# A change to a kernel

A Trainium2 kernel in Tile for eight cores. Each change is traced through the code before it is run; then its result is given, and at the end why.

## The inputs

From the reference program:

~~~python
kernel_name = 'mk_perceiver_d1_seqx_r2_522e7c'
~~~

The reference program's inputs, by name, type and shape, before any split over the cores:

~~~text
x: bfloat16 [1, 256, 512]
ctx_1024: bfloat16 [1, 25088, 512]
L0_xattn_Wq: bfloat16 [512, 512]
L0_xattn_Wk: bfloat16 [512, 512]
L0_xattn_Wv: bfloat16 [512, 512]
L0_xattn_gq: bfloat16 [32]
L0_xattn_bq: bfloat16 [32]
L0_xattn_gk: bfloat16 [32]
L0_xattn_bk: bfloat16 [32]
L0_xattn_Wp: bfloat16 [512, 512]
L0_xattn_bp: bfloat16 [512]
L0_attn_qkv_w: bfloat16 [512, 1536]
L0_attn_qkv_b: bfloat16 [1536]
L0_attn_out_w: bfloat16 [512, 512]
L0_attn_out_b: bfloat16 [512]
L0_ffn_ln_g: bfloat16 [512]
L0_ffn_ln_b: bfloat16 [512]
L0_ffn_router_w: bfloat16 [512, 8]
L0_ffn_up_W: bfloat16 [8, 512, 2048]
L0_ffn_up_b: bfloat16 [8, 2048]
L0_ffn_down_W: bfloat16 [8, 2048, 512]
L0_ffn_down_b: bfloat16 [8, 512]
L0_ffn_spec0_W: bfloat16 [2, 2048, 2048]
L0_ffn_spec0_b: bfloat16 [2, 2048]
L0_ffn_ln0_g: bfloat16 [2, 2048]
L0_ffn_ln0_b: bfloat16 [2, 2048]
L0_ffn_spec1a_W: bfloat16 [2, 2048, 1024]
L0_ffn_spec1a_b: bfloat16 [2, 1024]
L0_ffn_spec1b_W: bfloat16 [2, 1024, 2048]
L0_ffn_spec1b_b: bfloat16 [2, 2048]
L0_ffn_ln1_g: bfloat16 [2, 2048]
L0_ffn_ln1_b: bfloat16 [2, 2048]
L0_ffn_spec2_W: bfloat16 [2, 2048, 2048]
L0_ffn_spec2_b: bfloat16 [2, 2048]
~~~

## The kernel

This version passes the check below.

~~~python
from contextlib import ExitStack
import ml_dtypes
import numpy as np
import concourse.bass as bass
from concourse import mybir
BF = mybir.dt.bfloat16
F32 = mybir.dt.float32
I32 = mybir.dt.int32
ACT = mybir.ActivationFunctionType
OP = mybir.AluOpType
ALL = ("core_a", "core_b", "hbm")
GRP = [list(range(8))]
AX = mybir.AxisListType.X
def input_shard_spec():
    p = "L0_ffn_"
    s = {"ctx_1024": (None, ALL, None)}
    s[p + "up_W"] = (None, None, ALL)
    s[p + "up_b"] = (None, ALL)
    s[p + "down_W"] = (None, ALL, None)
    for n in ("spec0_W", "spec1a_W", "spec1b_W", "spec2_W"):
        s[p + n] = (None, None, ALL)
    for n in ("spec0_b", "ln0_g", "ln0_b", "spec1a_b", "spec1b_b", "ln1_g", "ln1_b", "spec2_b"):
        s[p + n] = (None, ALL)
    return s
def kernel(tc, ins, outs):
    nc = tc.nc
    V, S, P, G, D = nc.vector, nc.scalar, nc.tensor, nc.gpsimd, nc.sync
    pid = nc.sync.partition_id()
    f = lambda n: ins["L0_ffn_" + n]
    xa = lambda n: ins["L0_xattn_" + n]
    la = lambda n: ins["L0_attn_" + n]
    x, ctx, out = ins["x"], ins["ctx_1024"], outs[0]
    cen = np.zeros((128, 128), np.float32)
    for g in range(4):
        cen[32 * g:32 * g + 32, 32 * g:32 * g + 32] = np.eye(32) - 1 / 32
    msk = np.zeros((8, 128, 2, 32), np.float32)
    for c in range(8):
        for r in range(8):
            for h in range(2):
                for p in range(16):
                    msk[c, r * 16 + p, h] = (r * 32 + h * 16 + p) <= (c * 32 + np.arange(32))
    cst = np.concatenate([np.eye(128, dtype=np.float32), cen], 1).astype(ml_dtypes.bfloat16)
    cst_d = nc.inline_tensor(cst, name="cst_c")
    msk_d = nc.inline_tensor(msk.astype(ml_dtypes.bfloat16), name="msk_c")
    idf_d = nc.inline_tensor(np.eye(128, dtype=np.float32), name="idf_c")
    es = ExitStack()
    with es:
        W = es.enter_context(tc.sbuf_pool(name="persist", bufs=1))
        def T(shape, dt=BF, name=None):
            return W.tile(shape, dt, name=name)
        def rsqrt(pool, xin, yout, shape, iters, tag, flat=False):
            y = pool.tile(shape, F32, name=tag + "_y", tag=tag + "_y")
            t = pool.tile(shape, F32, name=tag + "_t", tag=tag + "_t")
            fl = (lambda a: a.rearrange("p a b -> p (a b)")) if flat else (lambda a: a)
            xin, yout, y, t = fl(xin), fl(yout), fl(y[:]), fl(t[:])
            V.tensor_scalar(y.bitcast(I32), xin.bitcast(I32), -0.5, float(0x5F3759DF), OP.mult, OP.add)
            for i in range(iters):
                V.scalar_tensor_tensor(t, y, -0.5, y, OP.mult, OP.mult)
                V.tensor_mul(t, t, xin)
                V.scalar_tensor_tensor(yout if i == iters - 1 else y, t, 1.5, y, OP.add, OP.mult)
        wpT = T([128, 4, 512], name="wpT")
        ones = T([128, 128], name="ones")
        xown = T([32, 512], name="xown")
        xTp = T([128, 4, 32], F32, name="xTp")
        cols = T([128, 80], F32, name="cols")
        dum = T([1, 1], F32, name="dum")
        cstt = T([128, 256], name="cstt")
        ident, cent = cstt[:, :128], cstt[:, 128:]
        gcol = T([128, 4], F32, name="gcol")
        gqs = T([128, 2], F32, name="gqs")
        qkvw = T([128, 4, 1536], name="qkvw")
        outw = T([128, 4, 512], name="outw")
        rw = T([128, 4, 8], name="rw")
        dnb = T([8, 512], name="dnb")
        vb = T([1, 512], name="vb")
        mask = T([128, 2, 32], name="mask")
        idf = T([128, 128], F32, name="idf")
        osb = T([128, 8, 4, 32], name="osb")
        oall = T([128, 8, 128], name="oall")
        ones5 = T([128, 128], name="ones5")
        mw = {n: T([128, 8 if n in ("up", "down") else 2, k, w], name=n) for n, k, w in
              (("up", 4, 256), ("spec1a", 16, 128), ("spec0", 16, 256), ("spec1b", 8, 256), ("spec2", 16, 256), ("down", 2, 512))}
        R = {}
        st1 = ExitStack()
        st1.enter_context(tc.manual_schedule(engines={mybir.EngineType.PE, mybir.EngineType.DVE, mybir.EngineType.Pool,
                                                      mybir.EngineType.Activation, mybir.EngineType.SP}))
        A = st1.enter_context(tc.sbuf_pool(name="s1", bufs=1))
        wkv = A.tile([128, 4, 2, 512], BF, name="wkv")
        qT = A.tile([128, 4, 256], BF, name="qT")
        ps0 = ExitStack()
        P0 = ps0.enter_context(tc.psum_pool(name="ps0", bufs=1))
        a0 = ExitStack()
        A0 = a0.enter_context(tc.sbuf_pool(name="s0", bufs=1))
        xn_ = A0.tile([128, 2, 512], BF, name="xnat")
        wk_n = A0.tile([128, 4, 512], BF, name="wk_n")
        wq_n = A0.tile([128, 4, 512], BF, name="wq_n", tag="wq_n", bufs=1)
        gr = A0.tile([4, 4, 32], BF, name="gr")
        rows = A.tile([80, 128], BF, name="rows")
        cT = [A.tile([128, 4, 512], BF, name="cT%d" % c, tag="cT%d" % c) for c in range(6)]
        cTs = A.tile([128, 4, 128], BF, name="cTs")
        warm = A0.tile([128, 512], BF, name="warm")
        V.memset(warm[:], 0.0)
        V.memset(ones[:], 1.0)
        S.activation(dum[:], ones[0:1, 0:1], ACT.Sigmoid)
        def load_chunk(c):
            D.dma_start_transpose(out=cT[c][:], in_=ctx[0, 512 * c:512 * c + 512])
        D.dma_start(out=xn_[:], in_=x[0].rearrange("(t p) c -> p t c", p=128))
        S.dma_start(out=cstt[:], in_=cst_d[:])
        D.dma_start(out=wq_n[:], in_=xa("Wq").rearrange("(o p) c -> p o c", p=128))
        S.dma_start(out=wk_n[:], in_=xa("Wk").rearrange("(o p) c -> p o c", p=128))
        load_chunk(0)
        for jp in range(2):
            D.dma_start_transpose(out=wkv[:, :, jp, 256:], in_=xa("Wv")[jp * 256:jp * 256 + 256])
        load_chunk(1)
        load_chunk(2)
        for i, n in enumerate(("gq", "bq", "gk", "bk")):
            S.dma_start(out=gr[i:i + 1], in_=xa(n).rearrange("(a b d) -> a b d", a=1, b=1).to_broadcast([1, 4, 32]))
        V.memset(ones5[:], 1.0 / 512)
        G.memset(cTs[:], 0.0)
        def mt(dt=F32, name="mt"):
            return P0.tile([128, 512] if dt == F32 else [128, 4, 128], dt, name=name, tag="mt", bufs=8)
        wps = mt(name="wps")
        for i in range(11):
            P.matmul(wps[:], lhsT=warm[:, :128], rhs=warm[:], start=True, stop=True)
        wqT = A0.tile([128, 4, 512], BF, name="wqT")
        def prep_w(nat, dst, v=lambda a: a):
            for c in range(4):
                ps = mt()
                for o in range(4):
                    P.matmul(ps[:, o * 128:o * 128 + 128], lhsT=nat[:, o, c * 128:c * 128 + 128], rhs=cent, start=True, stop=True)
                (V.tensor_copy if c % 2 else S.copy)(dst(c), v(ps[:]))
        xst = A0.tile([128, 2, 6], F32, name="xst")
        xmv = A0.tile([128, 2, 2], F32, name="xmv")
        xln = A0.tile([128, 2, 512], BF, name="xln")
        xlT = A0.tile([128, 4, 256], BF, name="xlT")
        for t in range(2):
            V.bn_stats(out=xst[:, t], in_=xn_[:, t])
        for t in range(2):
            V.bn_aggr(out=xmv[:, t], in_=xst[:, t])
        for t in range(2):
            V.tensor_scalar(xln[:, t], xn_[:, t], xmv[:, t, 0:1], None, OP.subtract)
        prep_w(wq_n, lambda c: wqT[:, c])
        for t in range(2):
            ps = mt(BF)
            for c in range(4):
                P.transpose(ps[:, c], xln[:, t, c * 128:c * 128 + 128], ident)
            V.tensor_copy(xlT[:, :, t * 128:t * 128 + 128], ps[:])
        ss4 = A0.tile([128, 4, 16], F32, name="ss4")
        sq4 = A0.tile([128, 4, 512], BF, name="sq4")
        r4 = A0.tile([128, 4, 16], F32, name="r4")
        n4 = A0.tile([128, 4, 512], BF, name="n4", tag="wq_n", bufs=1)
        def cTile(u):
            p, t = divmod(u, 25)
            return cTs[:] if t == 24 else cT[t // 4][:, :, (t % 4) * 128:(t % 4) * 128 + 128]
        def kv_mm(ps, u):
            for c in range(4):
                for g in range(4):
                    P.matmul(ps[32 * g:32 * g + 32], lhsT=cTile(u)[:, c, 32 * g:32 * g + 32], rhs=wkv[:, c, u // 25],
                             start=c == 0, stop=c == 3, tile_position=(0, 32 * g), skip_group_check=True)
        kvt = {}
        def kv_tile(a):
            kvt[a] = A.tile([128, 2, 512], BF, name="kv%d" % a, tag="kv", bufs=8)
            return kvt[a]
        kh_t = {}
        def khtile(a):
            kh_t[a] = A.tile([128, 4, 128], BF, name="kh%d" % a, tag="kh", bufs=5)
            return kh_t[a]
        h32 = lambda a: a.rearrange("p (h d) -> p h d", d=32)
        prep_w(wk_n, lambda c: wkv[:, c, :, :256], lambda a: a.rearrange("p (j n) -> p j n", j=2))
        p4 = []
        for t in range(2):
            ps = mt()
            for c in range(4):
                P.matmul(ps[:], lhsT=xlT[:, c, t * 128:t * 128 + 128], rhs=wqT[:, c], start=c == 0, stop=c == 3)
            S.activation(sq4[:, t], ps[:], ACT.Square)
            p4.append(ps)
        for a in (0, 2):
            ps = mt()
            for u in (a, a + 1):
                for c in range(4):
                    P.matmul(ps[:, (u - a) * 256:(u - a) * 256 + 256], lhsT=cTile(u)[:, c], rhs=wkv[:, c, 0, :256],
                             start=c == 0 and u == a, stop=c == 3, skip_group_check=True)
            S.activation(sq4[:, 2 + a // 2], ps[:], ACT.Square)
            p4.append(ps)
        for a in (0, 2):
            ps = mt()
            for u in (a, a + 1):
                for c in range(4):
                    P.matmul(ps[:, (u - a) * 256:(u - a) * 256 + 256], lhsT=cTile(u)[:, c], rhs=wkv[:, c, 0, 256:],
                             start=c == 0 and u == a, stop=c == 3, skip_group_check=True)
            S.copy(kv_tile(a)[:, :, 256:], ps[:].rearrange("p (u n) -> p u n", u=2))
        gps = mt(BF, "gps")
        P.transpose(gps[:, 0, :4], gr[:].rearrange("a b d -> a (b d)"), ident[:4, :4])
        def kv0(u):
            if u % 2 == 0:
                kv_tile(u)
            ps = mt()
            kv_mm(ps, u)
            S.copy(kvt[u - u % 2][:, u % 2], ps[:])
        kv0(4)
        kv0(5)
        xve = A0.tile([128, 2], F32, name="xve")
        V.tensor_scalar(xve[:], xmv[:, :, 1], 1e-5, 1e-5, OP.add, OP.mult)
        for h in range(2):
            V.tensor_reduce(out=ss4[:, 2 * h:2 * h + 2], in_=sq4[:, 2 * h:2 * h + 2].rearrange("p t (h d) -> p t h d", d=32), axis=AX, op=OP.add)
            if h == 0:
                for t in range(2):
                    V.tensor_scalar(ss4[:, t], ss4[:, t], 1 / 32, xve[:, t:t + 1], OP.mult, OP.add)
        V.tensor_scalar(ss4[:, 2:], ss4[:, 2:], 1 / 32, 1e-5, OP.mult, OP.add)
        rsqrt(A0, ss4[:], r4[:], [128, 4, 16], 2, "r4", flat=True)
        def mul4(t):
            V.tensor_tensor(out=h32(n4[:, t]), in0=h32(p4[t][:]), in1=r4[:, t].unsqueeze(2).to_broadcast([128, 16, 32]), op=OP.mult)
        def tr4(t):
            ps = mt(BF)
            for j in range(4):
                P.transpose(ps[:, j], n4[:, t, j * 128:j * 128 + 128], ident)
            return ps
        for t in (0, 1, 2):
            mul4(t)
        V.tensor_copy(gcol[:], gps[:, 0, :4])
        V.tensor_scalar(gqs[:], gcol[:, 0:2], 32 ** -0.5, None, OP.mult)
        gk, bk = gcol[:, 2:3], gcol[:, 3:4]
        for t in (0, 1, 2, 3):
            if t == 3:
                mul4(3)
            ps = tr4(t)
            if t < 2:
                V.tensor_scalar(qT[:, :, t * 128:t * 128 + 128], ps[:], gqs[:, 0:1], gqs[:, 1:2], OP.mult, OP.add)
            else:
                V.tensor_scalar(khtile(2 * t - 4)[:], ps[:], gk, bk, OP.mult, OP.add)
            if t == 2:
                kv0(6)
                kv0(7)
        ps0.close()
        a0.close()
        A1 = st1.enter_context(tc.sbuf_pool(name="s1b", bufs=1, reuse_waits="tile"))
        PS = st1.enter_context(tc.psum_pool(name="ps1", bufs=1, reuse_waits="tile"))
        def kv_step(u):
            if u % 2 == 0:
                kv_tile(u)
            ps = PS.tile([128, 512], F32, name="kvp", tag="kvp", bufs=1)
            kv_mm(ps, u)
            V.tensor_copy(kvt[u - u % 2][:, u % 2], ps[:])
        sq_t, ss_t, rs_t, kr_t = {}, {}, {}, {}
        def k_sq(a):
            sq_t[a] = A1.tile([128, 2, 256], BF, name="sq%d" % a, tag="sq", bufs=2)
            G.tensor_mul(sq_t[a][:], kvt[a][:, :, :256], kvt[a][:, :, :256])
        def k_red(a):
            s_ = a // 4
            if a % 4 == 0:
                ss_t[s_] = A1.tile([128, 2, 16], F32, name="ss%d" % s_, tag="ss", bufs=2)
                if a == 48:
                    V.memset(ss_t[s_][:], 32.0)
            V.tensor_reduce(out=ss_t[s_][:, (a // 2) % 2], in_=sq_t[a][:].rearrange("p u (h d) -> p (u h) d", d=32), axis=AX, op=OP.add)
        def newton_ops(s_):
            rs_t[s_] = A1.tile([128, 2, 16], BF, name="rs%d" % s_, tag="rs", bufs=2)
            y = A1.tile([128, 32], F32, name="ny", tag="ny", bufs=2)
            w = A1.tile([128, 32], F32, name="nu", tag="nu", bufs=2)
            fl = lambda a: a.rearrange("p a b -> p (a b)")
            x_, y_, u_, o_ = fl(ss_t[s_][:]), y[:], w[:], fl(rs_t[s_][:])
            ops = [lambda: V.tensor_scalar(x_, x_, 1 / 32, 1e-5, OP.mult, OP.add),
                   lambda: V.tensor_scalar(y_.bitcast(I32), x_.bitcast(I32), -0.5, float(0x5F3759DF), OP.mult, OP.add)]
            for i in range(2):
                ops += [lambda: V.scalar_tensor_tensor(u_, y_, -0.5, y_, OP.mult, OP.mult),
                        lambda: V.tensor_mul(u_, u_, x_),
                        lambda i=i: V.scalar_tensor_tensor(o_ if i else y_, u_, 1.5, y_, OP.add, OP.mult)]
            return ops
        def k_norm(a):
            kn = A1.tile([128, 2, 256], BF, name="kn%d" % a, tag="kn", bufs=3)
            r = rs_t[a // 4][:, (a // 2) % 2].rearrange("p (u h) -> p u h", u=2)
            for u in range(2):
                G.tensor_tensor(out=h32(kn[:, u]), in0=h32(kvt[a][:, u, :256]), in1=r[:, u].unsqueeze(2).to_broadcast([128, 8, 32]), op=OP.mult)
            kr_t[a] = A1.tile([128, 4, 128], BF, name="kr%d" % a, tag="kr", bufs=3)
            D.dma_start_transpose(out=kr_t[a][:], in_=kn[:].rearrange("p u n -> p (u n)"))
        def k_fin(a):
            V.tensor_scalar(khtile(a)[:], kr_t[a][:], gk, bk, OP.mult, OP.add)
        ats, ot = {}, {}
        def s_row(u):
            kh = kh_t[u - u % 2]
            X = [PS.tile([128, 2, 512], F32, name="sp", tag="sp", bufs=3) for _ in range(2)]
            for jj in range(2):
                for g in range(4):
                    r = slice(32 * g, 32 * g + 32)
                    P.matmul(X[g // 2][:, g % 2, jj * 256:jj * 256 + 256], lhsT=kh[r, 2 * (u % 2) + jj], rhs=qT[r, 2 * (u // 25) + jj],
                             start=True, stop=True, tile_position=(32 * g, 0))
            at = ats[u] = A1.tile([128, 4, 512], BF, name="at%d" % u, tag="at", bufs=4)
            for i in range(2):
                S.activation(at[:, 2 * i:2 * i + 2], X[i][:], ACT.Sigmoid)
        def av(u):
            jp, t = divmod(u, 25)
            if t == 0:
                ot[jp] = PS.tile([128, 2, 256], F32, name="OT%d" % jp, tag="OT", bufs=1)
            vv = kvt[u - u % 2]
            for jj in range(2):
                for g in range(4):
                    P.matmul(ot[jp][32 * g:32 * g + 32, jj], lhsT=vv[:, u % 2, 256 + (4 * jj + g) * 32:256 + (4 * jj + g) * 32 + 32],
                             rhs=ats[u][:, g, jj * 256:jj * 256 + 256], start=t == 0 and jj == 0, stop=t == 24,
                             tile_position=(0, 32 * g), skip_group_check=True)
            if t == 24:
                V.tensor_copy(osb[:, :, 2 * jp:2 * jp + 2].rearrange("p s j q -> p j s q"), ot[jp][:].rearrange("p j (s q) -> p j s q", s=8))
        def load_rest():
            n = 0
            yield lambda: D.dma_start(out=xown[:], in_=x[0, bass.ds(pid * 32, 32), :])
            for key, ap in (("bp", xa("bp").rearrange("(a p) -> a p", p=128)),
                            ("qkb", la("qkv_b")[0:1024].rearrange("(a p) -> a p", p=128)),
                            ("ob", la("out_b").rearrange("(a p) -> a p", p=128)),
                            ("lng", f("ln_g").rearrange("(a p) -> a p", p=128)),
                            ("lnb", f("ln_b").rearrange("(a p) -> a p", p=128)),
                            *[(k, f(k).rearrange("e (i p) -> (e i) p", p=128)) for k in
                              ("up_b", "spec0_b", "ln0_g", "ln0_b", "spec1a_b", "spec1b_b", "ln1_g", "ln1_b", "spec2_b")]):
                m = ap.shape[0]
                yield lambda n=n, m=m, ap=ap: D.dma_start(out=rows[n:n + m], in_=ap)
                R[key] = n
                n += m
            R["n"] = n
            yield lambda: D.dma_start(out=vb[:], in_=la("qkv_b")[1024:1536].rearrange("(a c) -> a c", a=1))
            yield lambda: D.dma_start(out=mask[:], in_=msk_d[bass.ds(pid, 1)].rearrange("a p h q -> (a p) h q"))
            yield lambda: D.dma_start(out=idf[:], in_=idf_d[:])
            yield lambda: D.dma_start(out=rw[:], in_=f("router_w").rearrange("(c p) e -> p c e", p=128))
            yield lambda: D.dma_start(out=dnb[:], in_=f("down_b")[:])
        def load_big():
            for h in range(2):
                yield lambda h=h: D.dma_start_transpose(out=wpT[:, :, 256 * h:256 * h + 256], in_=xa("Wp")[256 * h:256 * h + 256])
            for h in range(4):
                yield lambda h=h: D.dma_start(out=qkvw[:, h], in_=la("qkv_w")[128 * h:128 * h + 128])
            for h in range(2):
                yield lambda h=h: D.dma_start(out=outw[:, 2 * h:2 * h + 2], in_=la("out_w")[256 * h:256 * h + 256].rearrange("(c p) n -> p c n", p=128))
            for e in (1, 5, 0, 4, 2, 6, 3, 7):
                yield lambda e=e: D.dma_start(out=mw["up"][:, e], in_=f("up_W")[e].rearrange("(c p) n -> p c n", p=128))
            for n, h in (("spec1a", 2), ("spec0", 4), ("spec1b", 2), ("spec2", 4)):
                k = mw[n].shape[2] // h
                for e in range(2):
                    for i in range(h):
                        yield lambda n=n, e=e, i=i, k=k: D.dma_start(out=mw[n][:, e, i * k:i * k + k], in_=f(n + "_W")[e, i * k * 128:(i + 1) * k * 128].rearrange("(k p) n -> p k n", p=128))
            for e in (3, 7, 2, 0, 4, 6, 1, 5):
                yield lambda e=e: D.dma_start(out=mw["down"][:, e], in_=f("down_W")[e].rearrange("(i p) n -> p i n", p=128))
        loads, bigs = list(load_rest()), list(load_big())
        def next_load(q):
            if q:
                q.pop(0)()
        for a in (4, 6):
            k_sq(a)
        slot1 = [lambda: k_red(4), lambda: k_red(6)]
        nxt = 8
        nops = []
        for h in range(50):
            s_row(h)
            if h >= 2:
                av(h - 2)
            if h == 1:
                slot1 = newton_ops(1)
            if h % 4 == 3:
                nops = newton_ops((h + 5) // 4) if (h + 5) // 4 <= 12 else []
            mine, nops = nops[:4], nops[4:]
            for o in mine[:2]:
                o()
            for _ in range(2 if h < 2 else 1):
                if nxt < 50:
                    kv_step(nxt)
                    if nxt % 2:
                        k_sq(nxt - 1)
                    nxt += 1
            for o in mine[2:]:
                o()
            if h < 2:
                for o in slot1:
                    o()
            if h == 1:
                k_norm(4)
                k_norm(6)
            if h % 4 in (1, 2):
                a = h + 7 if h % 4 == 1 else h + 8
                if a < 50:
                    k_red(a)
            if h % 4 == 0 and h:
                for a in (h + 4, h + 6):
                    if a < 50:
                        k_norm(a)
            if h % 4 == 3:
                for a in (h + 1, h + 3):
                    if a < 50:
                        k_fin(a)
            if h in (0, 4, 8):
                load_chunk(3 + h // 4)
            if h == 5:
                D.dma_start_transpose(out=cTs[:, :, :64], in_=ctx[0, 3072:3136])
            if h >= 2:
                next_load(bigs)
                next_load(loads)
        while bigs:
            next_load(bigs)
        av(48)
        av(49)
        n = R["n"]
        ps = PS.tile([128, 4, 128], BF, name="rowps", tag="kvp", bufs=1)
        P.transpose(ps[:, 0, :n], rows[:n], ident[:n, :n])
        V.tensor_copy(cols[:, :n], ps[:, 0, :n])
        ps = PS.tile([128, 4, 128], BF, name="xops", tag="kvp", bufs=1)
        for c in range(4):
            P.transpose(ps[:, c, :32], xown[:, c * 128:c * 128 + 128], ident[:32, :32])
        V.tensor_tensor(out=xTp[:], in0=ps[:, :, :32], in1=cols[:, R["bp"]:R["bp"] + 4].unsqueeze(2).to_broadcast([128, 4, 32]), op=OP.add)
        def col(k, i=0, m=1):
            return cols[:, R[k] + i:R[k] + i + m]
        S.activation(dum[:], osb[0:1, 0, 3, 0:1], ACT.Exp)
        st1.close()
        def bcast(pairs, kind):
            with tc.collective(replica_groups=GRP, shared_outs=[d for d, _, _ in pairs], sems=1) as cc:
                (r,) = cc.sems
                tot = 0
                for d, s, pat in pairs:
                    kw = dict(sizes=pat[1]) if pat[1] else {}
                    kw[kind] = pat[0]
                    tot += cc.remote_dma_broadcast_einops(d, s, remote_sem=r, **kw)
                cc.wait_inc(r, tot, acquire=[d for d, _, _ in pairs])
        AG = ("R p f -> S p R f", None)
        A2A = ("R p S f -> S p R f", None)
        PT_ = ExitStack()
        B = PT_.enter_context(tc.sbuf_pool(name="s2", bufs=1))
        PT = PT_.enter_context(tc.psum_pool(name="ps2", bufs=1))
        bcast([(oall[:], osb[:].rearrange("p s j q -> p s (j q)"), A2A)], "rearrange")
        def pt(name, tag="pt", shape=(128, 4, 32), dt=F32, bufs=2):
            return PT.tile(list(shape), dt, name=name, tag=tag, bufs=bufs)
        ps = pt("osum")
        for r in range(8):
            P.matmul(ps[:].rearrange("p j q -> p (j q)"), lhsT=ident, rhs=oall[:, r], start=r == 0, stop=r == 7)
        oT = B.tile([128, 4, 32], BF, name="oT")
        V.tensor_copy(oT[:], ps[:])
        def proj(w, n, src, name, off=0):
            ps = pt(name, tag="pj", shape=(128, n, 32), bufs=1)
            for o in range(n):
                for c in range(4):
                    P.matmul(ps[:, o], lhsT=w[:, c, off + o * 128:off + o * 128 + 128], rhs=src[:, c],
                             start=o == 0 and c == 0, stop=c == 3, skip_group_check=True)
            return ps
        def bc4(a):
            return a.unsqueeze(1).to_broadcast([128, 4, 32])
        def cb(k, i=0, m=4):
            return col(k, i, m).unsqueeze(2).to_broadcast([128, m, 32])
        def centre(xb, xf, name):
            ps = pt(name + "m", shape=(128, 32))
            for c in range(4):
                P.matmul(ps[:], lhsT=ones5[:], rhs=xb[:, c], start=c == 0, stop=c == 3)
            d = B.tile([128, 4, 32], F32, name=name + "d")
            V.tensor_tensor(out=d[:], in0=xf[:], in1=bc4(ps[:]), op=OP.subtract)
            q = B.tile([128, 4, 32], BF, name=name + "q")
            V.tensor_mul(q[:], d[:], d[:])
            ps = pt(name + "v", shape=(128, 32))
            for c in range(4):
                P.matmul(ps[:], lhsT=ones5[:], rhs=q[:, c], start=c == 0, stop=c == 3)
            return d, ps
        ps = proj(wpT, 4, oT, "wp")
        x1b = B.tile([128, 4, 32], BF, name="x1b")
        x1 = B.tile([128, 4, 32], F32, name="x1")
        V.tensor_tensor(out=x1b[:], in0=ps[:], in1=xTp[:], op=OP.add)
        V.tensor_tensor(out=x1[:], in0=ps[:], in1=xTp[:], op=OP.add)
        d1, v1 = centre(x1b, x1, "l1")
        ve1 = B.tile([128, 32], F32, name="ve1")
        V.tensor_scalar(ve1[:], v1[:], 1e-5, None, OP.add)
        r1 = B.tile([128, 32], F32, name="r1")
        rsqrt(B, ve1[:], r1[:], [128, 32], 2, "l1n")
        xl = B.tile([128, 4, 32], BF, name="xl")
        V.tensor_tensor(out=xl[:], in0=d1[:], in1=bc4(r1[:]), op=OP.mult)
        x1o = B.tile([128, 4, 32], F32, name="x1o")
        G.tensor_tensor(out=x1o[:], in0=x1[:], in1=cb("ob"), op=OP.add)
        def elu1(off, name):
            ps = proj(qkvw, 4, xl, name, off)
            z = B.tile([128, 4, 32], F32, name="z" + name)
            V.tensor_tensor(out=z[:], in0=ps[:], in1=cb("qkb", off // 128), op=OP.add)
            zn = B.tile([128, 4, 32], F32, name="zn" + name)
            V.tensor_scalar(zn[:], z[:], 0.0, None, OP.min)
            ze = B.tile([128, 4, 32], F32, name="ze" + name)
            S.activation(ze[:], zn[:], ACT.Exp)
            o = B.tile([128, 4, 32], BF, name="e" + name)
            fl = lambda a: a[:].rearrange("p a b -> p (a b)")
            V.scalar_tensor_tensor(fl(o), fl(z), 0.0, fl(ze), OP.max, OP.add)
            return o
        va = B.tile([128, 4, 33], BF, name="va")
        G.memset(va[:, :, 32:], 1.0)
        kp = elu1(512, "k")
        vps = pt("vps", tag="vps", shape=(128, 128), bufs=1)
        for c in range(4):
            for j in range(4):
                P.matmul(vps[32 * j:32 * j + 32], lhsT=xl[:, c], rhs=qkvw[:, c, 1024 + j * 128:1152 + j * 128], start=c == 0, stop=False,
                         tile_position=(0, 32 * j), skip_group_check=True)
        for j in range(4):
            P.matmul(vps[32 * j:32 * j + 32], lhsT=ones[:1, :32], rhs=vb[:, j * 128:j * 128 + 128], start=False, stop=True,
                     tile_position=(0, 32 * j), skip_group_check=True)
        S.copy(va[:, :, :32], vps[:].rearrange("p (g d) -> p g d", d=32))
        kall = B.tile([128, 8, 4, 32], BF, name="kall")
        vaug = B.tile([128, 8, 4, 33], BF, name="vaug")
        bcast([(kall[:].rearrange("p r j q -> p r (j q)"), kp[:].rearrange("p j q -> p (j q)"), AG),
               (vaug[:].rearrange("p h a b -> p h (a b)"), va[:].rearrange("p a b -> p (a b)"),
                ("R (j h p) f -> S (R p) (j h) f", {"j": 4, "h": 2}))], "repeat")
        qp = elu1(0, "q")
        dum2 = B.tile([1, 1], F32, name="dum2")
        S.activation(dum2[:], qp[0:1, 0, 0:1], ACT.Gelu)
        kst = B.tile([128, 4, 2, 8, 16], BF, name="kst")
        for j in range(4):
            V.tensor_copy(kst[:, j].rearrange("p h r k -> p r h k"), kall[:, :, j].rearrange("p r (h k) -> p r h k", h=2))
        sc = pt("sc", tag="sc", shape=(128, 4, 2, 4, 2, 32), bufs=1)
        scs = B.tile([128, 4, 4, 2, 32], BF, name="scs")
        av_ = pt("av", tag="vps", shape=(128, 4, 33), bufs=1)
        for j in range(4):
            for h in range(2):
                for g in range(4):
                    P.matmul(sc[:, g, 0, j, h], lhsT=kst[32 * g:32 * g + 32, j, h].rearrange("p r k -> p (r k)"),
                             rhs=qp[32 * g:32 * g + 32, j], start=True, stop=True, tile_position=(32 * g, 0), skip_group_check=True)
        for g in range(4):
            V.tensor_tensor(out=scs[:, g], in0=sc[:, g, 0], in1=mask[:].unsqueeze(1).to_broadcast([128, 4, 2, 32]), op=OP.mult)
        for g in range(4):
            for j in range(4):
                for h in range(2):
                    P.matmul(av_[32 * g:32 * g + 32, j], lhsT=scs[:, g, j, h], rhs=vaug[:, 2 * j + h, g],
                             start=j == 0 and h == 0, stop=h == 1, tile_position=(0, 32 * g), skip_group_check=True)
        nr = B.tile([128, 4, 1], F32, name="nr")
        V.tensor_scalar(nr[:], av_[:, :, 32:], 1e-6, None, OP.add)
        V.reciprocal(nr[:], nr[:])
        ao = B.tile([128, 4, 32], BF, name="ao")
        V.tensor_tensor(out=ao[:], in0=av_[:, :, :32], in1=nr[:].to_broadcast([128, 4, 32]), op=OP.mult)
        aT = B.tile([128, 4, 32], BF, name="aT")
        V.transpose(aT[:].rearrange("p j q -> p (j q)"), ao[:].rearrange("p j q -> p (j q)"))
        ps = proj(outw, 4, aT, "ow")
        x2b = B.tile([128, 4, 32], BF, name="x2b")
        x2 = B.tile([128, 4, 32], F32, name="x2")
        V.tensor_tensor(out=x2b[:], in0=ps[:], in1=x1o[:], op=OP.add)
        V.tensor_tensor(out=x2[:], in0=ps[:], in1=x1o[:], op=OP.add)
        d2, v2 = centre(x2b, x2, "l2")
        ve2 = B.tile([128, 2, 32], F32, name="ve2")
        V.tensor_scalar(ve2[:, 0], v2[:], 1 + 1e-5, 1e-10, OP.mult, OP.add)
        V.tensor_scalar(ve2[:, 1], v2[:], 1e-5, None, OP.add)
        d2g = B.tile([128, 4, 32], F32, name="d2g")
        G.tensor_tensor(out=d2g[:], in0=d2[:], in1=cb("lng"), op=OP.mult)
        r2 = B.tile([128, 2, 32], F32, name="r2")
        rsqrt(B, ve2[:], r2[:], [128, 2, 32], 2, "l2n", flat=True)
        nxf = B.tile([128, 4, 32], F32, name="nxf")
        V.tensor_tensor(out=nxf[:], in0=d2g[:], in1=bc4(r2[:, 0]), op=OP.mult)
        nx = B.tile([128, 4, 32], BF, name="nx")
        V.tensor_tensor(out=nx[:], in0=nxf[:], in1=cb("lnb"), op=OP.add)
        nxa = W.tile([128, 8, 4, 32], BF, name="nxa")
        bcast([(nxa[:].rearrange("p r j q -> p r (j q)"), nx[:].rearrange("p j q -> p (j q)"), AG)], "repeat")
        hid = B.tile([128, 4, 32], F32, name="hid")
        xh = B.tile([128, 4, 32], F32, name="xh")
        lg = pt("lg", shape=(32, 8))
        for c in range(4):
            P.matmul(lg[:], lhsT=nx[:, c], rhs=rw[:, c], start=c == 0, stop=c == 3)
        lgs = B.tile([32, 8], F32, name="lgs")
        V.tensor_copy(lgs[:], lg[:])
        m8 = B.tile([32, 8], F32, name="m8")
        V.max(out=m8[:], in_=lgs[:])
        mid = B.tile([32, 1], F32, name="mid")
        V.tensor_tensor(out=mid[:], in0=m8[:, 0:1], in1=m8[:, 1:2], op=OP.add)
        V.tensor_scalar(mid[:], mid[:], 0.5, None, OP.mult)
        ld = B.tile([32, 8], F32, name="ld")
        V.tensor_scalar(ld[:], lgs[:], mid[:], None, OP.subtract)
        S.activation(ld[:], ld[:], ACT.Tanh)
        V.tensor_scalar(ld[:], ld[:], 0.5, 0.5, OP.mult, OP.add)
        wm = B.tile([32, 8], F32, name="wm")
        V.tensor_scalar(wm[:], lgs[:], m8[:, 1:2], None, OP.is_ge)
        wt = B.tile([32, 8], BF, name="wt")
        V.tensor_tensor(out=wt[:], in0=wm[:], in1=ld[:], op=OP.mult)
        ps = pt("wb", shape=(128, 8, 32))
        for e in range(8):
            P.matmul(ps[:, e], lhsT=wt[:, e:e + 1].to_broadcast([32, 128]), rhs=ident[:32, :32], start=True, stop=True,
                     skip_group_check=True)
        wb = B.tile([128, 256], BF, name="wb")
        V.tensor_copy(wb[:], ps[:].rearrange("p e q -> p (e q)"))
        wB = W.tile([128, 8, 8, 32], BF, name="wB")
        bcast([(wB[:].rearrange("p r e q -> p r (e q)"), wb[:], AG)], "repeat")
        ps = pt("wtp", shape=(8, 32), dt=BF)
        P.transpose(ps[:], wt[:], ident[:32, :32])
        wT = W.tile([8, 32], BF, name="wT")
        V.tensor_copy(wT[:], ps[:])
        G.tensor_tensor(out=hid[:], in0=d2[:], in1=bc4(r2[:, 1]), op=OP.mult)
        G.tensor_tensor(out=xh[:], in0=x2[:], in1=hid[:], op=OP.add)
        ps = pt("xht", shape=(128, 128))
        for c in range(4):
            P.matmul(ps[32 * c:32 * c + 32], lhsT=xh[:, c], rhs=idf[:], start=True, stop=True, tile_position=(0, 32 * c),
                     skip_group_check=True)
        xhT = W.tile([128, 128], F32, name="xhT")
        S.copy(xhT[:], ps[:])
        PT_.close()
        B = es.enter_context(tc.sbuf_pool(name="s3", bufs=1))
        PF = es.enter_context(tc.psum_pool(name="ps3", bufs=1))
        yp = PF.tile([128, 4, 256], F32, name="yp")
        def fz(name, shape=(128, 2, 256), dt=F32, tag="z", bufs=3):
            return PF.tile(list(shape), dt, name=name, tag=tag, bufs=bufs)
        es.enter_context(tc.manual_schedule(engines={mybir.EngineType.PE, mybir.EngineType.DVE, mybir.EngineType.Activation}))
        Hs = {e: B.tile([128, 8, 2, 256], BF, name="H%d" % e) for e in (1, 5, 0, 4, 2, 6)}
        T1 = {e: B.tile([128, 8, 256], BF, name="T1_%d" % e) for e in (1, 5)}
        SA = {p: B.tile([128, 8, 8], F32, name="SA%d" % p) for p in (0, 1)}
        dsts = [Hs[e][:].rearrange("p r i q -> p r (i q)") for e in Hs] + [T1[e][:] for e in T1] + [SA[p][:] for p in SA]
        ces = ExitStack()
        cc = ces.enter_context(tc.collective(replica_groups=GRP, shared_outs=dsts, sems=len(dsts)))
        def send(i, src):
            inc = cc.remote_dma_broadcast_einops(dsts[i], src, remote_sem=cc.sems[i], repeat=AG[0])
            cc.wait_inc(cc.sems[i], inc, acquire=[dsts[i]])
        h1, hw_ = {}, {}
        def up(e):
            ps = fz("up")
            for i in range(2):
                for c in range(4):
                    P.matmul(ps[:, i], lhsT=mw["up"][:, e, c, i * 128:i * 128 + 128], rhs=nxa[:, :, c, :],
                             start=i == 0 and c == 0, stop=c == 3, skip_group_check=True)
            h1[e] = B.tile([128, 2, 256], BF, name="h1_%d" % e, tag="h1", bufs=5)
            for i in range(2):
                S.activation(h1[e][:, i], ps[:, i], ACT.Gelu, bias=col("up_b", 2 * e + i))
        def weigh(e, h2):
            hw_[e] = B.tile([128, 2, 256], BF, name="hw%d" % e, tag="hw", bufs=4)
            for i in range(2):
                V.tensor_tensor(out=hw_[e][:, i].rearrange("p (r q) -> p r q", r=8), in0=h2[:, i].rearrange("p (r q) -> p r q", r=8),
                                in1=wB[:, :, e], op=OP.mult)
        ydone = [0]
        def down(e):
            ydone[0] += 1
            for o in range(4):
                for i in range(2):
                    P.matmul(yp[:, o], lhsT=mw["down"][:, e, i, o * 128:o * 128 + 128], rhs=hw_[e][:, i],
                             start=ydone[0] == 1 and i == 0 and o % 2 == 0, stop=ydone[0] == 8 and i == 1, skip_group_check=True)
        def spec(w, src, nk):
            ps = fz("sp")
            for i in range(2):
                for k in range(nk):
                    P.matmul(ps[:, i], lhsT=w[:, k, i * 128:i * 128 + 128], rhs=src(k), start=i == 0 and k == 0, stop=k == nk - 1,
                             skip_group_check=True)
            return ps
        zz = {}
        st = {p: B.tile([128, 2, 4], F32, name="st%d" % p) for p in (0, 1)}
        def z_evac(e, ps, b):
            z = zz[e] = B.tile([128, 2, 256], BF, name="zz%d" % e, tag="zz", bufs=4)
            q = B.tile([128, 2, 256], BF, name="zq%d" % e, tag="zq", bufs=2)
            for i in range(2):
                S.activation(z[:, i], ps[:, i], ACT.Identity, bias=col(*b(i)))
            V.tensor_mul(q[:], z[:], z[:])
            return z, q
        def stats(zq, p, n):
            ps = fz("st", (128, 2, 2), tag="m", bufs=2)
            for k in range(2):
                for t in range(2):
                    for i in range(2):
                        P.matmul(ps[:, k, t:t + 1], lhsT=zq[k][:, i, t * 128:t * 128 + 128], rhs=ones[:, :1],
                                 start=t == 0 and k == 0 and i == 0, stop=i == 1, skip_group_check=True)
            V.tensor_copy(st[p][:, n], ps[:].rearrange("p k t -> p (k t)"))
        def ln_coef(p):
            r = B.tile([128, 8], F32, name="r%d" % p)
            V.tensor_reduce(out=r[:], in_=SA[p][:].rearrange("p r k -> p k r"), axis=AX, op=OP.add)
            V.tensor_scalar(r[:], r[:], 1 / 2048, None, OP.mult)
            m, q = [r[:].rearrange("p (n k t) -> p n k t", n=2, k=2)[:, :, k] for k in range(2)]
            vr = B.tile([128, 2, 2], F32, name="vr%d" % p)
            V.tensor_mul(vr[:], m, m)
            V.tensor_tensor(out=vr[:], in0=q, in1=vr[:], op=OP.subtract)
            V.tensor_scalar(vr[:], vr[:], 0.0, 1e-5, OP.max, OP.add)
            ab = B.tile([128, 2, 2, 2], F32, name="ab%d" % p)
            rsqrt(B, vr[:], ab[:, 0], [128, 2, 2], 2, "lnr%d" % p, flat=True)
            V.tensor_mul(ab[:, 1], m, ab[:, 0])
            hl = B.tile([128, 2, 8], BF, name="hl%d" % p)
            fl = ab[:].rearrange("p k n t -> p (k n t)")
            V.tensor_copy(hl[:, 0], fl)
            V.tensor_tensor(out=hl[:, 1], in0=fl, in1=hl[:, 0], op=OP.subtract)
            return hl
        def ln_bcast(hl, n):
            ps = fz("lb", (128, 2, 2, 128), tag="m", bufs=2)
            for k in range(2):
                for t in range(2):
                    for v in range(2):
                        i = k * 4 + n * 2 + t
                        P.matmul(ps[:, k, t], lhsT=hl[:, v, i:i + 1].to_broadcast([128, 128]), rhs=ident,
                                 start=k == 0 and t == 0 and v == 0, stop=v == 1, skip_group_check=True)
            return ps
        def ln_apply(e, ps):
            zh = B.tile([128, 2, 256], BF, name="zh%d" % e, tag="zh", bufs=2)
            tm = B.tile([128, 2, 256], F32, name="tm%d" % e, tag="tm", bufs=2)
            bb = lambda k: ps[:, k].rearrange("p t q -> p (t q)").unsqueeze(1).to_broadcast([128, 2, 256])
            V.tensor_tensor(out=tm[:], in0=zz[e][:], in1=bb(0), op=OP.mult)
            V.tensor_tensor(out=zh[:], in0=tm[:], in1=bb(1), op=OP.subtract)
            return zh
        def h2_tile(e):
            return B.tile([128, 2, 256], BF, name="h2_%d" % e, tag="h2", bufs=3)
        fl3 = lambda a: a[:].rearrange("p i q -> p (i q)")
        order = list(Hs)
        for e in (1, 5, 0, 4):
            up(e)
            send(order.index(e), fl3(h1[e]))
        t1 = {}
        def s1a(n, e):
            ps = fz("s1a", (128, 256))
            for k in range(16):
                P.matmul(ps[:], lhsT=mw["spec1a"][:, n, k], rhs=Hs[e][:, k // 2, k % 2], start=k == 0, stop=k == 15)
            t1[e] = B.tile([128, 256], BF, name="t1_%d" % e)
            S.activation(t1[e][:], ps[:], ACT.Gelu, bias=col("spec1a_b", n))
            send(6 + n, t1[e][:])
        for e in (2, 6, 3, 7):
            up(e)
            if e == 3:
                weigh(3, h1[3])
            if e == 7:
                weigh(7, h1[7])
        s1a(0, 1)
        send(4, fl3(h1[2]))
        s1a(1, 5)
        send(5, fl3(h1[6]))
        down(3)
        down(7)
        H_ = lambda e: (lambda k: Hs[e][:, k // 2, k % 2])
        z0 = z_evac(0, spec(mw["spec0"][:, 0], H_(0), 16), lambda i: ("spec0_b", i))
        p4_ = spec(mw["spec0"][:, 1], H_(4), 16)
        stats(z0, 0, 0)
        z4 = z_evac(4, p4_, lambda i: ("spec0_b", 2 + i))
        p1_ = spec(mw["spec1b"][:, 0], lambda k: T1[1][:, k], 8)
        stats(z4, 0, 1)
        send(8, st[0][:].rearrange("p n k -> p (n k)"))
        z1 = z_evac(1, p1_, lambda i: ("spec1b_b", i))
        p5_ = spec(mw["spec1b"][:, 1], lambda k: T1[5][:, k], 8)
        stats(z1, 1, 0)
        z5 = z_evac(5, p5_, lambda i: ("spec1b_b", 2 + i))
        def act2(e, ps, b, g=None):
            h = h2_tile(e)
            for i in range(2):
                S.activation(h[:, i], ps[:, i], ACT.Gelu, bias=col(*b(i)), scale=col(*g(i)) if g else 1.0)
            weigh(e, h)
        p2_ = spec(mw["spec2"][:, 0], H_(2), 16)
        stats(z5, 1, 1)
        send(9, st[1][:].rearrange("p n k -> p (n k)"))
        hl0 = ln_coef(0)
        act2(2, p2_, lambda i: ("spec2_b", i))
        p6_ = spec(mw["spec2"][:, 1], H_(6), 16)
        for n, e in enumerate((0, 4)):
            zh = ln_apply(e, ln_bcast(hl0, n))
            act2(e, zh, lambda i: ("ln0_b", 2 * n + i), lambda i: ("ln0_g", 2 * n + i))
        down(2)
        hl1 = ln_coef(1)
        act2(6, p6_, lambda i: ("spec2_b", 2 + i))
        lb = [ln_bcast(hl1, n) for n in range(2)]
        down(0)
        down(4)
        for n, e in enumerate((1, 5)):
            zh = ln_apply(e, lb[n])
            h = h2_tile(e)
            for i in range(2):
                V.tensor_scalar(h[:, i], zh[:, i], col("ln1_g", 2 * n + i), col("ln1_b", 2 * n + i), OP.mult, OP.add)
            weigh(e, h)
        down(6)
        down(1)
        down(5)
        ysb = [B.tile([128, 8, 2, 32], BF, name="ysb%d" % h) for h in range(2)]
        yall = [W.tile([128, 8, 64], BF, name="yall%d" % h) for h in range(2)]
        for h, e in ((0, V.tensor_copy), (1, S.copy)):
            e(ysb[h][:].rearrange("p s j q -> p j s q"), yp[:, 2 * h:2 * h + 2].rearrange("p j (s q) -> p j s q", s=8))
        ces.close()
        bcast([(yall[h][:], ysb[h][:].rearrange("p s j q -> p s (j q)"), A2A) for h in range(2)], "rearrange")
        ps = fz("ysum", (128, 128), tag="m", bufs=2)
        for o in range(4):
            P.matmul(ps[32 * o:32 * o + 32], lhsT=wT[:], rhs=dnb[:, o * 128:o * 128 + 128], start=True, stop=False,
                     tile_position=(0, 32 * o), skip_group_check=True)
        for r in range(8):
            for o in range(4):
                P.matmul(ps[32 * o:32 * o + 32], lhsT=yall[o // 2][:, r, (o % 2) * 32:(o % 2) * 32 + 32], rhs=ident, start=False, stop=r == 7,
                         tile_position=(0, 32 * o), skip_group_check=True)
        fo = B.tile([128, 128], BF, name="fo")
        V.tensor_tensor(out=fo[:], in0=ps[:], in1=xhT[:], op=OP.add)
        fa = W.tile([128, 8, 128], BF, name="fa")
        bcast([(fa[:], fo[:], AG)], "repeat")
        od = out[0].rearrange("(r q) (o f) -> o q r f", q=32, o=4)
        for o in range(4):
            (D if o % 2 else S).dma_start(out=od[o], in_=fa[32 * o:32 * o + 32])
~~~

## The check

Each version is built for the chip and then run in the instruction-level simulator with its race detector on. The run must end, and the outputs must be finite and agree with the reference within bounds. A version can fail by a data race, a semaphore race, a deadlock, NaN or inf, wrong values, a read of memory that it has not written, or a refusal by the build. The simulator fills memory that was never written with NaN and refuses most reads of bytes that still belong to an earlier tile. Tile gives a tile its slot at its first write; tiles of one tag take their slots in the order in which the code first writes them, while other ready work may be reordered; a deadlock over slots is found when the kernel is built.

## Change 1, to the kernel above

~~~diff
--- before.py
+++ after.py
@@ -107,7 +107,7 @@
         D.dma_start(out=xn_[:], in_=x[0].rearrange("(t p) c -> p t c", p=128))
         S.dma_start(out=cstt[:], in_=cst_d[:])
         D.dma_start(out=wq_n[:], in_=xa("Wq").rearrange("(o p) c -> p o c", p=128))
-        S.dma_start(out=wk_n[:], in_=xa("Wk").rearrange("(o p) c -> p o c", p=128))
+        D.dma_start(out=wk_n[:], in_=xa("Wk").rearrange("(o p) c -> p o c", p=128))
         load_chunk(0)
         for jp in range(2):
             D.dma_start_transpose(out=wkv[:, :, jp, 256:], in_=xa("Wv")[jp * 256:jp * 256 + 256])
@@ -145,6 +145,8 @@
             for c in range(4):
                 P.transpose(ps[:, c], xln[:, t, c * 128:c * 128 + 128], ident)
             V.tensor_copy(xlT[:, :, t * 128:t * 128 + 128], ps[:])
+        for i in range(4):
+            P.matmul(wps[:], lhsT=warm[:, :128], rhs=warm[:], start=True, stop=True)
         ss4 = A0.tile([128, 4, 16], F32, name="ss4")
         sq4 = A0.tile([128, 4, 512], BF, name="sq4")
         r4 = A0.tile([128, 4, 16], F32, name="r4")
@@ -159,7 +161,7 @@
                              start=c == 0, stop=c == 3, tile_position=(0, 32 * g), skip_group_check=True)
         kvt = {}
         def kv_tile(a):
-            kvt[a] = A.tile([128, 2, 512], BF, name="kv%d" % a, tag="kv", bufs=8)
+            kvt[a] = A.tile([128, 2, 512], BF, name="kv%d" % a, tag="kv", bufs=9)
             return kvt[a]
         kh_t = {}
         def khtile(a):
@@ -340,46 +342,46 @@
                 q.pop(0)()
         for a in (4, 6):
             k_sq(a)
-        slot1 = [lambda: k_red(4), lambda: k_red(6)]
         nxt = 8
-        nops = []
         for h in range(50):
             s_row(h)
             if h >= 2:
                 av(h - 2)
-            if h == 1:
-                slot1 = newton_ops(1)
-            if h % 4 == 3:
-                nops = newton_ops((h + 5) // 4) if (h + 5) // 4 <= 12 else []
-            mine, nops = nops[:4], nops[4:]
-            for o in mine[:2]:
+            nops = []
+            if h in (1, 2):
+                nops = newton_ops(h) if h == 1 else []
+            elif h % 4 == 1 and (h + 7) // 4 <= 12:
+                nops = newton_ops((h + 7) // 4)
+            for o in nops[:3]:
                 o()
-            for _ in range(2 if h < 2 else 1):
+            for i in range(2 if h < 4 else 1):
                 if nxt < 50:
                     kv_step(nxt)
-                    if nxt % 2:
+                    if nxt % 2 or nxt == 49:
                         k_sq(nxt - 1)
                     nxt += 1
-            for o in mine[2:]:
+                for o in nops[3:6] if i == 0 else []:
+                    o()
+            if h == 0:
+                k_red(4)
+                k_red(6)
+            if h in (1, 2):
+                k_red(6 + 2 * h)
+            for o in nops[6:]:
                 o()
-            if h < 2:
-                for o in slot1:
+            if h == 2:
+                for o in newton_ops(2):
                     o()
-            if h == 1:
-                k_norm(4)
-                k_norm(6)
-            if h % 4 in (1, 2):
-                a = h + 7 if h % 4 == 1 else h + 8
+            if h >= 3 and h % 4 in (3, 0):
+                a = h + 9 if h % 4 == 3 else h + 10
                 if a < 50:
                     k_red(a)
-            if h % 4 == 0 and h:
-                for a in (h + 4, h + 6):
-                    if a < 50:
-                        k_norm(a)
-            if h % 4 == 3:
-                for a in (h + 1, h + 3):
-                    if a < 50:
-                        k_fin(a)
+            for a in ((4, 6) if h == 1 else (8, 10) if h == 3 else (h + 6, h + 8) if h % 4 == 2 and h > 2 else ()):
+                if a < 50:
+                    k_norm(a)
+            a = {3: 4, 4: 6, 5: 8, 6: 10}.get(h) if h < 7 else h + 3 if h % 4 == 1 else h + 4 if h % 4 == 2 else None
+            if a is not None and a < 50:
+                k_fin(a)
             if h in (0, 4, 8):
                 load_chunk(3 + h // 4)
             if h == 5:
~~~

### Trace

1. Hunks in the diff's order.
 - `wk_n` load moves from the `S` queue to the `D` queue; same tile, same bytes.
 - Four more matmuls into `wps` (tag `mt`, 8 PSUM bufs) after the `xlT` copies.
 - Tag `kv` goes from 8 to 9 bufs in pool `s1`.
 - The main loop: `slot1` is gone; `kv_step` runs twice per trip while `h < 4` (was `h < 2`); `newton_ops`, `k_red`, `k_norm` and `k_fin` get new trip numbers. Tags touched: `sq`, `ss`, `rs`, `ny`, `nu`, `kn`, `kr`, `kh`, `kv`, `kvp`. The lines `if h in (0, 4, 8): load_chunk(3 + h // 4)` and `if h == 5:` stay as context.

2. `wk_n` on `D`. `D.dma_start(out=wk_n[:], ...)` is a plain DRAM to SBUF load, legal on that queue, and still precedes `prep_w(wk_n, ...)` in the code. The reader waits on that DMA through the tile's dependency. Closed.

3. The added matmuls. `wps` is the first `mt` tile. `prep_w(wq_n)` takes four more and the two transposes two more, seven in all. The eighth takes the last free slot, and the ninth needs a released slot; that of `wps` can serve, its last accessor being now the fourth added matmul. That matmul is earlier on PE than the ninth tile's writer, and depends only on `warm`, which `V.memset(warm[:], 0.0)` fills. Each has `start=True, stop=True`, `wps` is never read, and its bank belongs to no other live tile. No cycle arises.

4. Space for one more `kv` slot: 2*512*2 = 2048 bytes. Does the sum still fit?
 - Persist, first part without `mw`: 4096+256+1024+512+320+4+512+16+8+12288+4096+64+1024+1024+128+512+2048+2048+256 = 30236.
 - `mw`: 16384+8192+16384+8192+16384+16384 = 81920.
 - Late `W` tiles: 2048+4096+64+512+2048+2048 = 10816. Persist is 122972.
 - `s1`: 8192+2048+256+24576+1024+18432+5120 = 59648.
 - `s1b`: 2048+256+128+512+3072+3072+16384 = 25472.
 - `s0` is about 24.9 KB and is closed before `s1b` opens.
 
 The total is 208092. The Trainium skill's SBUF page gives about 208 KiB usable, 212992 bytes. About 4900 bytes remain, and padding of the few small tiles costs some hundred. It fits.

5. `sq` ring (2 bufs). `k_sq(4)` and `k_sq(6)` come before the loop. At h=0 `kv_step(8)`, `kv_step(9)`, then `k_sq(8)` on Pool waits for `k_red(4)`, which stands later in h=0 on DVE. Does DVE reach it? The DVE work before it is the two `kvp` copies, which need only PE. Yes. At h=1 `k_sq(10)` needs `k_red(6)` from h=0; at h=2 `k_sq(12)` needs `k_red(8)` from h=1; at h=3 `k_sq(14)` needs `k_red(10)` from h=2. Middle: `k_sq(20)` at h=9 needs `k_red(16)` at h=7. The ring holds.

6. `ss`, `rs` and Newton. `newton_ops(1)` at h=1 follows `k_red(4)` and `k_red(6)` at h=0; `newton_ops(2)` at the end of h=2 follows `k_red(8)` (h=1) and `k_red(10)` (h=2). `newton_ops(3)` at h=5 follows `k_red(12)` (h=3) and `k_red(14)` (h=4). The last is `newton_ops(12)` at h=41, after `k_red(48)` at h=39, whose `V.memset(ss_t[s_][:], 32.0)` fills the unused half. The slices `[:3]`, `[3:6]`, `[6:]` cover all eight ops in order. No op is lost.

7. `k_norm` and `k_fin`. `k_norm(4)`, `k_norm(6)` come at h=1 after `nops[6:]`; 8 and 10 at h=3; 12 and 14 at h=6. `kr` has 3 bufs: `kr10` at h=3 needs `k_fin(4)`, which stands just after it in h=3 on DVE and needs only `kr4`. So SP waits, DVE does not wait on SP beyond `kr4`, and the chain ends. `kr14` at h=6 needs `k_fin(8)` from h=5. `kh`: `s_row(4)` uses `k_fin(4)` from h=3, `s_row(6)` that of h=4, `s_row(12)` that of h=9, `s_row(48)` that of h=45. `kh10` at h=6 reuses `kh0`, last read by `s_row(1)`. Every key exists before its use.

8. `kv` ring with 9 slots. The tenth tile, `kv18`, needs `kv0`, last read by `av(1)` at h=3. `kv_step(18)` now runs at h=6. That is satisfied by earlier work.

9. The steps also read context chunks. Is each chunk loaded before its reader? `nxt` starts at 8: h=0 does 8, 9; h=1 does 10, 11; h=2 does 12, 13; h=3 does 14, 15; h=4 does 16. `cTile(16)`: `divmod(16, 25)` gives t=16, so it reads `cT[16 // 4]`, which is `cT[4]`, columns 0 to 127.

 Writers of `cT[4]`: before the loop only `load_chunk(0)`, `load_chunk(1)` and `load_chunk(2)` run. In the loop `load_chunk(3)` runs at the end of h=0, `load_chunk(4)` at the end of h=4, `load_chunk(5)` at the end of h=8. In trip h=4 the `kv_step` loop stands above the `load_chunk` line. So `kv_mm(ps, 16)` takes `lhsT=cTile(u)[:, c, ...]` from `cT[4]` before any line has written it.

10. Could dependency tracking put the load first? Dependencies follow the code's order: the load is a later write after the read, so the load would wait for the matmul and not the reverse. PE and SP are also under `manual_schedule`. Nothing before this fills those bytes under the name `cT4`. For comparison, in the earlier code u=16 fell at h=6, two trips after the load at h=4.

11. The same happens once more: for h of 4 and up u = h + 12, so u=20 falls at h=8 and reads `cT[5]` before `load_chunk(5)` at the end of h=8. `cT[3]` is fine: u=12 at h=2, load at h=0. `cTs` is fine: u=24 at h=12, load at h=5.

12. Weighing. The space, the rings and the Newton order close. The remaining fault is certain on every schedule: `kv_step(16)` reads `cT[4]` in trip h=4 before its load. The bytes are either NaN fill or a tile without a written slot, so the read itself should be caught, ahead of any NaN in the output. A refusal at build over the unwritten tile is a lesser possibility. The forecast is a read of memory never written.

Verdict before the run: it reads memory that it has not written, or goes out of bounds (chance of passing: 3 in 100).

### Result

The version read memory that it had not written, or went out of bounds.

~~~text
concourse.bass_interp.WorkerFailure: Worker process crashed during simulation: 1 (exit code 1), 2 (exit code 1), 3 (exit code 1), 4 (exit code 1), 5 (exit code 1), 6 (exit code 1), 7 (exit code 1), 8 (exit code 1)
Worker 1 raised RuntimeError: Attempt to read data for sbuf tensor cT4_146 (id: 42) accessed memory that's uninitialized
(The other workers' errors are in this exception's `raised`, and on stderr.)
~~~

## Trying a fix

Step 9 found it: `cT4_146` in the message is `cT[4]`, which `kv_step(16)` reads at h=4 above its load. Step 11 gives `cT[5]` the same slip at h=8. Both loads must stand before those trips, so one line pair moves them.

~~~diff
--- before.py
+++ after.py
@@ -383,6 +383,6 @@
             if a is not None and a < 50:
                 k_fin(a)
-            if h in (0, 4, 8):
-                load_chunk(3 + h // 4)
+            if h in (0, 3, 6):
+                load_chunk(3 + h // 3)
             if h == 5:
                 D.dma_start_transpose(out=cTs[:, :, :64], in_=ctx[0, 3072:3136])
~~~

Chunks 3, 4 and 5 are now loaded in trips 0, 3 and 6, ahead of their readers at h=2, 4 and 8. On SP, chunk 4 follows `kr10`, which waits for `k_fin(4)` on DVE in h=3; chunk 5 follows `kr14`, which waits for `k_fin(8)` in h=5. Neither wait reaches forward to the new readers, so no cycle arises. No space is added. The risk left is a fault later in the re-timed loop that the early crash hid; the rings recount cleanly. Chance of passing: 92 in 100.

The patched version passed the check.

The run confirms that loads at h=3 and h=6 feed `kv_step(16)` and `kv_step(20)`; the patched version was not run on a chip. The patch cures the fault and keeps the rest of change 1. It gives up part of one lead: chunk 4 is issued one trip before its reader, where the kernel before the change had two. The sentence above that both loads must stand before those trips is too strict: by the order of the code, a load in the same trip but above the `kv_step` loop would also come before its reader (not run). No run tested the chunk 5 move alone.

## Why change 1 failed

Tile takes dependencies from the order of the code, so a load written below its reader waits for that reader and cannot feed it. Before the change, the single step per trip from h=2 on kept each chunk's first reader two trips behind its load. A chip would be harmed too (not run): the matmul would multiply whatever the bytes held, giving wrong keys and values.

The trace in hindsight. Steps 9 to 11 decided the case and hold: the early step, the code order that gives it no load to wait for, and the second late load. Step 12 left open whether the build would refuse the kernel; the result settles that the simulator stopped at the read. The pass of the patched version also supports the closings of steps 4 to 8 on space, rings and Newton order, whose lines the patch leaves as they were.

To carry over. When the steps or the loads of a software-pipelined loop move to other trips, recompute the trip in which each loaded chunk is first read, and check that its load stands earlier in the code, including the order within the same trip.
